# A change to a kernel

A Trainium2 kernel in raw Bass. Each change is traced through the code before it is run; then its result is given, and at the end why.

## The inputs

From the reference program:

~~~python
kernel_name = 'mk_conv_preact_d1_conv_nchw256_e9570a'
_drawn_inputs = setup_inputs
def setup_inputs(seed: int = 0):
    np.random.seed(seed)
    _w = jnp.asarray
    def _rec_inputs():
        import jax
        import jax.numpy as jnp
        _gk = jax.random.key(seed)
        x = -7.109e-05 + 0.9999 * jax.random.normal(jax.random.fold_in(_gk, 1), (16, 256, 128, 128), jnp.float32)
        return x
    x = _rec_inputs()
    def _L0_conv_setup():
        import jax, jax.numpy as jnp
        import numpy as np
        POS_IDX = np.array([0, 2, 4, 10, 14, 20, 22, 24])
        NEG_IDX = np.array([6, 7, 8, 11, 13, 16, 17, 18])
        def _build_rpdc_kernel(weight):
            C = weight.shape[0]
            w = weight.reshape(C, 1, 9)
            tap = w[:, :, 1:]
            buf = jnp.zeros((C, 1, 25), dtype=weight.dtype)
            buf = buf.at[:, :, POS_IDX].set(tap)
            buf = buf.at[:, :, NEG_IDX].set(-tap)
            return buf.reshape(C, 1, 5, 5)
        key = jax.random.key(seed)
        kx, kw = jax.random.split(key)
        x = jax.random.normal(kx, (16, 256, 128, 128), dtype=jnp.float32)
        weight = jax.random.normal(kw, (256, 1, 3, 3), dtype=jnp.float32) * 0.1
        return {'x': x, 'weight': weight}
    _L0_conv_all = _L0_conv_setup()
    _L0_conv_in = {k: v for k, v in _L0_conv_all.items() if k in ('weight', )}
    del _L0_conv_all
    return {
        "x": x,
        "L0_conv_weight": _L0_conv_in["weight"],
    }
def setup_inputs(seed=0):
    import zlib
    import numpy as np
    out = dict(_drawn_inputs(seed))
    spreads = {}
    factors = {}
    for name, (base, spread) in spreads.items():
        noise = np.random.default_rng([zlib.crc32(name.encode()), seed]).standard_normal(out[name].shape)
        drawn = base * np.exp(spread * noise) if base else spread * noise
        out[name] = jnp.asarray(drawn.astype(out[name].dtype))
    for name, factor in factors.items():
        out[name] = (out[name] * factor).astype(out[name].dtype)
    return out
~~~

## The kernel

This version passes the check below. Lines that stand in the diff are not repeated here, as marked.

~~~python
from contextlib import ExitStack
import numpy as np
# ... lines 3 to 46 stand in the diff
        def sb(name, shape, dt=F32):
# ... lines 48 to 460 stand in the diff
        m[:, wi, max(0, wi - 2 * HALO):min(OUTW, wi + 1)] = 1.0
    return m.reshape(P, -1)
def kernel(x, L0_conv_weight):
    import numpy as _np
    import concourse.bacc as _bacc
    from concourse import mybir as _mybir
    from concourse.bass_utils import run_bass_kernel_spmd as _run
    nc = _bacc.Bacc("TRN2", target_bir_lowering=False, num_devices=1)
    arrays = {
        "x_dram": _np.ascontiguousarray(x),
        "taps_dram": _np.ascontiguousarray(_np.asarray(L0_conv_weight).reshape(-1, TAPS + 1)[:, 1:].T),
        "tap_select_dram": tap_selection(),
        "band_mask_dram": band_positions(),
    }
    args = [nc.dram_tensor(n, a.shape, _mybir.dt.from_np(a.dtype), kind="ExternalInput").ap()
            for n, a in arrays.items()]
    out = nc.dram_tensor("out_dram", arrays["x_dram"].shape, _mybir.dt.float32, kind="ExternalOutput").ap()
    preact_conv(nc, *args, out)
    r = _run(nc, [arrays], core_ids=[0])
    return r.results[0]["out_dram"]
~~~

## The check

Each version is built for the chip and then run in the instruction-level simulator with its race detector on. The run must end, and the outputs must be finite and agree with the reference within bounds. A version can fail by a data race, a semaphore race, a deadlock, NaN or inf, wrong values, a read of memory that it has not written, or a refusal by the build. The simulator fills memory that was never written with NaN and refuses most reads of bytes that still belong to an earlier tile.

## Change 1, to the kernel above

~~~diff
--- before.py
+++ after.py
@@ -3,44 +3,41 @@
 import concourse.bass as bass
 from concourse import mybir
 F32 = mybir.dt.float32
-F32R = mybir.dt.float32r
 ALU = mybir.AluOpType
 ACT = mybir.ActivationFunctionType
 P = 128
 BLK = 32
 QR = P // BLK
+HP = P // 2
 HALO = 2
 OUTW = BLK - 2 * HALO
 TAPS = 8
 PERIOD = 5
-DH = 5
-DIAGS = DH + QR - 1
+DIAGS = 5 + QR - 1
+NJ = DIAGS * PERIOD
 CG = 8
 QB = 4
 SLOTS = 4
 PAIRS = CG // 2
 RING = 4
-AHEAD = 3
-BANKS = 2
 EPS = 1e-5
 POS = [0, 2, 4, 10, 14, 20, 22, 24]
 NEG = [6, 7, 8, 11, 13, 16, 17, 18]
-SCALE_STEPS = ["inverse", "square", "ratio", "scale"]
-def after(t, step):
-    return t * len(SCALE_STEPS) + (SCALE_STEPS.index(step) + 1)
+QUADRANTS = (0, 2, 1, 3)
+EVENT = 2
 def preact_conv(nc, x, taps, tap_select, band_mask, out):
     B, C, H, W = x.shape
     G = C // CG
     assert H == P and B // QB == SLOTS
     NBLK = -(-W // OUTW)
     WP = NBLK * OUTW
-    GAP = WP - W
     ROWS = QB * NBLK
     IS = BLK + 2
     HALF = ROWS // 2 * BLK
     REPS = -(-OUTW // PERIOD)
-    NJ = DH * PERIOD
     N_ALL = CG * H * W
+    IMG = CG * WP
+    ULEN = QB * IMG + 2 * HALO
     x_q = x.rearrange("(k b) (g c) (i q) w -> g k b q i c w", b=QB, c=CG, q=QR)
     out_q = out.rearrange("(k b) (g c) (i q) w -> g k b q i c w", b=QB, c=CG, q=QR)
     with ExitStack() as ctx:
@@ -48,413 +45,366 @@
             return ctx.enter_context(nc.sbuf_tensor(name, shape, dt))
         def sem(name):
             return ctx.enter_context(nc.semaphore(name))
-        SLOT = CG * QB * WP + 2 * HALO
-        xt = sb("xt", [P, SLOTS, SLOT])
-        patches = sb("patches", [P, 2, 2 * ROWS, IS])
-        hi = sb("hi", [P, RING, 2 * ROWS, IS], F32R)
-        lo = sb("lo", [P, RING, 2 * ROWS, IS], F32R)
+        xt = sb("xt", [P, SLOTS, QB, CG, WP])
+        u = sb("u", [P, 2, ULEN])
+        patches = sb("patches", [P, RING, 2 * ROWS, IS])
         z = sb("z", [P, 2, QB, CG // 2 * NBLK, BLK])
-        bands = sb("bands", [P, CG, 2, 3 * QR, BLK], F32R)
+        bands = sb("bands", [P, CG, 3 * QR, BLK])
         periods = sb("periods", [P, C, NJ])
-        per_hi = sb("per_hi", [P, CG, DIAGS * PERIOD], F32R)
-        per_lo = sb("per_lo", [P, CG, DIAGS * PERIOD], F32R)
         mask = sb("mask", [P, REPS * PERIOD])
         ones = sb("ones", [P, P])
         eps = sb("eps", [P, 1])
+        spare = sb("spare", [P, 1])
         sums = sb("sums", [P, 2, 2, QB])
-        mean = sb("mean", [P, SLOTS, QB])
-        var = sb("var", [P, QB])
+        minus_mean = sb("minus_mean", [P, SLOTS, QB])
         root = sb("root", [P, QB])
         inverse = sb("inverse", [P, QB])
-        square = sb("square", [P, QB])
-        ratio = sb("ratio", [P, QB])
-        spare = sb("spare", [P, 1])
-        scale = sb("scale", [P, SLOTS, QB])
-        scratch = xt[0:TAPS, SLOTS - 2:SLOTS].rearrange("p k n -> p (k n)")
+        scale = sb("scale", [P, QB])
+        shift = sb("shift", [P, QB])
+        scratch = xt[0:TAPS, SLOTS - 2:SLOTS].rearrange("p k b c w -> p (k b c w)")
         select_t = scratch[:, 0:NJ * P].rearrange("t (j k) -> t j k", j=NJ)
         taps_t = scratch[:, NJ * P:NJ * P + C]
-        conv = ctx.enter_context(nc.psum_tensor("conv", [P, BANKS, 2, 512], F32))
+        conv = ctx.enter_context(nc.psum_tensor("conv", [P, 2, 2, 512], F32))
         totals = ctx.enter_context(nc.psum_tensor("totals", [P, 512 // QB, QB], F32))
+        stat = ctx.enter_context(nc.psum_tensor("stat", [P, 512 // QB, QB], F32))
         unused = ctx.enter_context(nc.psum_tensor("unused", [P, CG, W], F32))
-        loaded = [sem(f"loaded{k}") for k in range(SLOTS)]
-        stored = sem("stored")
+        var, mean_p, half_p, ratio_p = (stat[:, j, :] for j in range(4))
+        loaded = [[sem(f"loaded{k}_{b}") for b in range(QB)] for k in range(SLOTS)]
+        stored = [sem(f"stored{b}") for b in range(QB)]
         consts_in = sem("consts_in")
         ones_set = sem("ones_set")
         zeros_set = sem("zeros_set")
+        bands_zeroed = sem("bands_zeroed")
         period_made = sem("period_made")
         period_kept = sem("period_kept")
-        per_hi_made = sem("per_hi_made")
-        per_lo_made = sem("per_lo_made")
-        band_hi_made = sem("band_hi_made")
-        band_lo_made = sem("band_lo_made")
+        band_made = sem("band_made")
         sum_made = sem("sum_made")
-        d2_made = sem("d2_made")
+        square_made = sem("square_made")
         totals_made = sem("totals_made")
         mean_made = sem("mean_made")
         root_made = sem("root_made")
-        scale_step = sem("scale_step")
-        border_set = sem("border_set")
+        inverse_made = sem("inverse_made")
+        half_made = sem("half_made")
+        ratio_made = sem("ratio_made")
+        scale_made = sem("scale_made")
+        shift_made = sem("shift_made")
+        u_made = sem("u_made")
         patches_made = sem("patches_made")
-        ends_set = sem("ends_set")
-        hi_made = sem("hi_made")
-        lo_made = sem("lo_made")
         conv_made = sem("conv_made")
-        bank_free = sem("bank_free")
+        z_made = sem("z_made")
         added = sem("added")
-        def x_cols(k, first, n):
-            at = xt[:, k, HALO + first:HALO + first + 1]
-            return bass.AP(tensor=at.tensor, offset=at.offset, ap=[at.ap[0], [CG * WP, QB], [WP, CG], [1, n]])
-        def slot_image(k, b):
-            return x_cols(k, 0, W)[:, b]
-        def bands_of(c, part):
-            return bands[:, c, part, QR - HALO:QR - HALO + DIAGS, 0:REPS * PERIOD].rearrange("p e (a r) -> p e a r", r=PERIOD)
-        def repeated(v):
-            return v.rearrange("p (e r) -> p e r", r=PERIOD).unsqueeze(2).broadcast_to([P, DIAGS, REPS, PERIOD])
-        def mask_of():
-            return mask[:, :].rearrange("p (a r) -> p a r", r=PERIOD).unsqueeze(1)\
-                .broadcast_to([P, DIAGS, REPS, PERIOD])
-        periods_g = periods[:, :, :].rearrange("p (g c) j -> p g c j", c=CG)
+        def image(k, b):
+            return xt[:, k, b, :, 0:W]
+        def u_image(buf, b):
+            at = u[:, buf, b * IMG + HALO:(b + 1) * IMG + HALO]
+            return at.rearrange("p (c w) -> p c w", w=WP)[:, :, 0:W]
         block = ctx.enter_context(nc.Block())
         @block.sync
         def _(sp):
-            def load(g, k):
-                for b in range(QB):
-                    for q in range(QR):
-                        sp.dma_start(slot_image(k, b)[q * BLK:(q + 1) * BLK], x_q[g, k, b, q])\
-                            .then_inc(loaded[k], 16)
-            def store(g, k):
+            def load(g, k, b):
+                for q in QUADRANTS:
+                    sp.dma_start(image(k, b)[q * BLK:(q + 1) * BLK], x_q[g, k, b, q])\
+                        .then_inc(loaded[k][b], 16)
+            def store(g, k, b):
                 t = g * SLOTS + k
-                for b in range(QB):
-                    sp.wait_ge(added, (t * 2 + 1) * QB + b + 1)
-                    for q in range(QR):
-                        sp.dma_start(out_q[g, k, b, q], slot_image(k, b)[q * BLK:(q + 1) * BLK])\
-                            .then_inc(stored, 16)
-                sp.wait_ge(stored, (t * 16 + 16) * QB * QR)
+                sp.wait_ge(added, (t * 2 + 1) * QB + b + 1)
+                for q in QUADRANTS:
+                    sp.dma_start(out_q[g, k, b, q], image(k, b)[q * BLK:(q + 1) * BLK])\
+                        .then_inc(stored[b], 16)
+            def reload(g, k, b):
+                sp.wait_ge(stored[b], (g * SLOTS + k + 1) * 16 * QR)
+                load(g + 1, k, b)
             sp.dma_start(select_t, tap_select).then_inc(consts_in, 16)
             sp.dma_start(taps_t, taps).then_inc(consts_in, 16)
             sp.dma_start(mask[:, :], band_mask).then_inc(consts_in, 16)
             for k in range(SLOTS):
                 if k == SLOTS - 2:
                     sp.wait_ge(period_made, NJ)
-                load(0, k)
+                for b in range(QB):
+                    load(0, k, b)
             with sp.Fori(0, G - 1) as g:
                 for k in range(SLOTS):
-                    store(g, k)
-                    load(g + 1, k)
+                    store(g, k, 0)
+                    store(g, k, 1)
+                    reload(g, k, 0)
+                    store(g, k, 2)
+                    reload(g, k, 1)
+                    store(g, k, 3)
+                    reload(g, k, 2)
+                    reload(g, k, 3)
             for k in range(SLOTS):
-                store(G - 1, k)
+                for b in range(QB):
+                    store(G - 1, k, b)
+            for b in range(QB):
+                sp.wait_ge(stored[b], G * SLOTS * 16 * QR)
         @block.tensor
         def _(pe):
-            pe.wait_ge(consts_in, 48)
-            for j in range(NJ):
-                if j >= 2 * BANKS:
-                    pe.wait_ge(period_kept, j - 2 * BANKS + 1)
-                nc.tensor.matmul(conv[:, j // 2 % BANKS, j % 2, 0:C], select_t[:, j, :], taps_t,
-                                 start=True, stop=True).then_inc(period_made, 1)
-            pe.wait_ge(ones_set, 2)
-            def total(k, what):
-                nc.tensor.matmul(totals[:, what, :], ones[:, :], sums[:, k % 2, what, :], start=True, stop=True)\
+            def pair_of(k, c):
+                return patches[:, (k * PAIRS + c // 2) % RING].rearrange("p (b n) i -> p b n i", b=QB)
+            def above(k, c, half, start, stop):
+                return nc.tensor.matmul(
+                    conv[:, c % 2, half, 0:HALF], bands[HP:P, c, 2 * QR:3 * QR, :],
+                    pair_of(k, c)[HP:P, half * 2:half * 2 + 2, c % 2 * NBLK:(c % 2 + 1) * NBLK, 0:BLK],
+                    start=start, stop=stop)
+            def below(k, c, half, start, stop):
+                return nc.tensor.matmul(
+                    conv[:, c % 2, half, 0:HALF], bands[0:HP, c, 0:QR, :],
+                    pair_of(k, c)[0:HP, half * 2:half * 2 + 2, c % 2 * NBLK:(c % 2 + 1) * NBLK, 2:2 + BLK],
+                    start=start, stop=stop)
+            def centre(k, c, half):
+                return nc.tensor.matmul(
+                    conv[:, c % 2, half, 0:HALF], bands[:, c, QR:2 * QR, :],
+                    pair_of(k, c)[:, half * 2:half * 2 + 2, c % 2 * NBLK:(c % 2 + 1) * NBLK, 1:1 + BLK],
+                    start=False, stop=False)
+            def begin(t, k, c, g, fresh):
+                if k == 0:
+                    pe.wait_ge(band_made, g * CG + c + 1)
+                if c % 2 == 0:
+                    pe.wait_ge(patches_made, t * PAIRS + c // 2 + 1)
+                if not fresh:
+                    pe.wait_ge(z_made, t * CG + c - 1)
+                below(k, c, 0, True, False)
+                above(k, c, 1, True, False)
+            def finish(k, c):
+                below(k, c, 1, False, True)
+                above(k, c, 0, False, True).then_inc(conv_made, 1)
+            def total(e, what):
+                nc.tensor.matmul(totals[:, what, :], ones[:, :], sums[:, e % 2, what, :], start=True, stop=True)\
                     .then_inc(totals_made, 1)
             def quads(g, first, last):
                 for k in range(SLOTS):
                     t = g * SLOTS + k
                     for c in range(CG):
-                        if k == 0:
-                            pe.wait_ge(band_hi_made, g * CG + c + 1)
-                            pe.wait_ge(band_lo_made, g * CG + c + 1)
-                        if c % 2 == 0:
-                            pe.wait_ge(lo_made, t * PAIRS + c // 2 + 1)
-                        pe.wait_ge(bank_free, t * CG + c + 1)
-                        n = 0
-                        for shift in (1, 0, -1):
-                            e = QR * (1 - shift)
-                            for part, moving in ((0, hi), (0, lo), (1, hi)):
-                                pair = moving[:, (k * PAIRS + c // 2) % RING].rearrange(
-                                    "p (b n) i -> p b n i", b=QB)
-                                for half in range(2):
-                                    mm = nc.tensor.matmul(
-                                        conv[:, c % BANKS, half, 0:HALF],
-                                        bands[:, c, part, e:e + QR, :],
-                                        pair[:, half * (QB // 2):(half + 1) * (QB // 2),
-                                             c % 2 * NBLK:(c % 2 + 1) * NBLK, 1 + shift:1 + shift + BLK],
-                                        start=(n == 0), stop=(n == 8))
-                                n += 1
-                        mm.then_inc(conv_made, 1)
-                        if c == 0:
-                            pe.wait_ge(d2_made, t * QB + QB)
-                            if last and k + 1 >= SLOTS:
+                        if not (first and k == 0 and c == 0):
+                            finish((k if c else k - 1) % SLOTS, (c - 1) % CG)
+                        begin(t, k, c, g, first and k == 0 and c < 2)
+                        for half in range(2):
+                            centre(k, c, half)
+                        if c == EVENT and not (last and k == SLOTS - 1):
+                            pe.wait_ge(square_made, (t + 2) * QB)
+                            if last and k == SLOTS - 2:
                                 total(k, slice(0, 1))
                             else:
-                                pe.wait_ge(sum_made, (t + 1) * QB + QB)
+                                pe.wait_ge(sum_made, (t + 3) * QB)
                                 total(k, slice(0, 2))
+            pe.wait_ge(consts_in, 48)
+            for j in range(NJ):
+                if j >= 4 and j % 2 == 0:
+                    pe.wait_ge(period_kept, j // 2 - 1)
+                nc.tensor.matmul(conv[:, j // 2 % 2, 0, j % 2 * C:(j % 2 + 1) * C], select_t[:, j, :], taps_t,
+                                 start=True, stop=True).then_inc(period_made, 1)
+            pe.wait_ge(ones_set, 2)
             pe.wait_ge(sum_made, QB)
-            total(-1, slice(1, 2))
+            total(0, slice(1, 2))
+            pe.wait_ge(square_made, QB)
+            pe.wait_ge(sum_made, 2 * QB)
+            total(1, slice(0, 2))
+            pe.wait_ge(period_kept, NJ // 2)
             quads(0, True, False)
             with pe.Fori(1, G - 1) as g:
                 quads(g, False, False)
             quads(G - 1, False, True)
+            finish(SLOTS - 1, CG - 1)
         @block.scalar
         def _(act):
-            def sum_x(t, g, k, images):
-                act.wait_ge(loaded[k % SLOTS], (g * 16 + 16) * QB * QR)
-                for b in images:
-                    if b > 0:
-                        act.wait_ge(sum_made, t * QB + b)
-                    elif not isinstance(t, int) or t > 0:
-                        act.wait_ge(d2_made, t * QB)
-                    nc.scalar.activation(unused[:, :, :], slot_image(k % SLOTS, b), ACT.Identity,
-                                         accum_out=sums[:, (k - 1) % 2, 1, b:b + 1]).then_inc(sum_made, 1)
+            def sum_x(t, g, k, b):
+                act.wait_ge(loaded[k % SLOTS][b], (g * 16 + 16) * QR)
+                if not isinstance(t, int) or t >= 2:
+                    act.wait_ge(totals_made, t - 1)
+                if b > 0:
+                    act.wait_ge(sum_made, t * QB + b)
+                elif not isinstance(t, int) or t > 0:
+                    act.wait_ge(square_made, t * QB)
+                nc.scalar.activation(unused[:, :, :], image(k % SLOTS, b), ACT.Identity,
+                                     accum_out=sums[:, k % 2, 1, b:b + 1]).then_inc(sum_made, 1)
             def make_mean(t, k):
                 act.wait_ge(totals_made, t + 1)
-                nc.scalar.activation(mean[:, k % SLOTS, :], totals[:, 1, :], ACT.Identity, scale=1.0 / N_ALL)\
+                nc.scalar.activation(minus_mean[:, k % SLOTS, :], totals[:, 1, :], ACT.Identity, scale=-1.0 / N_ALL)\
                     .then_inc(mean_made, 1)
-            def set_border(t, k):
-                act.wait_ge(mean_made, t + 1)
-                m = mean[:, k % SLOTS, :].unsqueeze(2).unsqueeze(3)
-                nc.scalar.activation(x_cols(k % SLOTS, W, GAP), m.broadcast_to([P, QB, CG, GAP]), ACT.Identity)\
-                    .then_inc(border_set, 1)
-                act.wait_ge(border_set, t * 2 + 1)
-                nc.scalar.activation(x_cols(k % SLOTS, -HALO, HALO)[:, :, 0:1], m.broadcast_to([P, QB, 1, HALO]),
-                                     ACT.Identity).then_inc(border_set, 1)
-            def squares(t, k, images):
-                act.wait_ge(mean_made, t + 1)
-                for b in images:
-                    if b > 0:
-                        act.wait_ge(d2_made, t * QB + b)
-                    nc.scalar.activation(unused[:, :, :], slot_image(k % SLOTS, b), ACT.Square,
-                                         bias=mean[:, k % SLOTS, b:b + 1], scale=-1.0,
-                                         accum_out=sums[:, k % 2, 0, b:b + 1]).then_inc(d2_made, 1)
-            def take_root(t, first):
+            def squares(t, k, b):
+                if b > 0:
+                    act.wait_ge(square_made, t * QB + b)
+                else:
+                    act.wait_ge(mean_made, t + 1)
+                    act.wait_ge(sum_made, t * QB + QB)
+                nc.scalar.activation(unused[:, :, :], image(k % SLOTS, b), ACT.Square,
+                                     bias=minus_mean[:, k % SLOTS, b:b + 1],
+                                     accum_out=sums[:, (k - 1) % 2, 0, b:b + 1]).then_inc(square_made, 1)
+            def take_root(t, k):
                 act.wait_ge(totals_made, t + 2)
-                if not first:
-                    act.wait_ge(scale_step, after(t - 1, "scale"))
-                nc.scalar.activation(var[:, :], totals[:, 0, :], ACT.Identity, bias=eps[:, :], scale=1.0 / N_ALL)\
+                if not isinstance(t, int) or t >= 1:
+                    act.wait_ge(shift_made, t)
+                nc.scalar.activation(var, totals[:, 0, :], ACT.Identity, bias=eps[:, :], scale=1.0 / N_ALL)\
                     .then_inc(root_made, 1)
+                nc.scalar.activation(mean_p, minus_mean[:, k % SLOTS, :], ACT.Identity).then_inc(root_made, 1)
                 nc.scalar.activation(root[:, :], totals[:, 0, :], ACT.Sqrt, bias=eps[:, :], scale=1.0 / N_ALL)\
                     .then_inc(root_made, 1)
-            def ends(n, buffer, k, quad):
-                if not isinstance(n, int) or n >= 2:
-                    act.wait_ge(lo_made, n - 1)
-                act.wait_ge(mean_made, quad + 1)
-                m = mean[:, k % SLOTS, :].unsqueeze(2).unsqueeze(3).broadcast_to([P, QB, 2 * NBLK, 2])
-                v = patches[:, buffer].rearrange("p (b n) i -> p b n i", b=QB)
-                nc.scalar.activation(v[:, :, :, 0:IS:IS - 1], m, ACT.Identity).then_inc(ends_set, 1)
-            def split_hi(n, slot, quad):
-                if slot % PAIRS < 2:
-                    ends(n, slot % PAIRS, slot // PAIRS, quad)
-                    act.wait_ge(ends_set, quad * 2 + slot % PAIRS + 1)
-                act.wait_ge(patches_made, n + 1)
-                if not isinstance(n, int) or n >= RING:
-                    act.wait_ge(bank_free, (n - RING) * 2 + 2 + BANKS)
-                nc.scalar.activation(hi[:, slot % RING], patches[:, slot % 2], ACT.Identity).then_inc(hi_made, 1)
-            def round_periods(g):
-                if not isinstance(g, int) or g >= 1:
-                    act.wait_ge(band_hi_made, g * CG)
-                    act.wait_ge(per_lo_made, g * QR)
-                for q in range(QR):
-                    part = slice(q * BLK, (q + 1) * BLK)
-                    nc.scalar.activation(per_hi[part, :, q * PERIOD:q * PERIOD + NJ], periods_g[part, g],
-                                         ACT.Identity).then_inc(per_hi_made, 1)
-            def quads(g, first, last):
+            def normalize(t, k, b):
+                act.wait_ge(shift_made, t + 1)
+                if not isinstance(t, int) or t >= 2:
+                    act.wait_ge(patches_made, (t - 1) * PAIRS)
+                nc.scalar.activation(u_image(k % 2, b), image(k % SLOTS, b), ACT.Identity,
+                                     scale=scale[:, b:b + 1], bias=shift[:, b:b + 1]).then_inc(u_made, 1)
+            def after_event(t, g, k, left):
+                if left >= 1:
+                    take_root(t + 1, k + 1)
+                if left >= 2:
+                    make_mean(t + 2, k + 2)
+                    squares(t + 2, k + 2, 0)
+                    squares(t + 2, k + 2, 1)
+                if left >= 1:
+                    for b in range(QB):
+                        normalize(t + 1, k + 1, b)
+                if left >= 2:
+                    squares(t + 2, k + 2, 2)
+                    squares(t + 2, k + 2, 3)
+                if left >= 3:
+                    for b in range(QB):
+                        sum_x(t + 3, g + (k + 3) // SLOTS, k + 3, b)
+            def quads(g, last):
                 nc.scalar.activation(spare[:, :], ones[:, 0:1], ACT.Sqrt)
                 for k in range(SLOTS):
-                    t = g * SLOTS + k
-                    ahead = not (last and k + 1 >= SLOTS)
-                    for p in range(PAIRS):
-                        if not (last and k * PAIRS + p + AHEAD >= SLOTS * PAIRS):
-                            split_hi(t * PAIRS + p + AHEAD, k * PAIRS + p + AHEAD, t + (p + AHEAD) // PAIRS)
-                        half = range(p % 2 * (QB // 2), (p % 2 + 1) * (QB // 2))
-                        if p == 0:
-                            take_root(t, first and k == 0)
-                        if p == 0 and ahead:
-                            make_mean(t + 1, k + 1)
-                            set_border(t + 1, k + 1)
-                        if p < 2 and ahead:
-                            squares(t + 1, k + 1, half)
-                        if p >= 2 and not (last and k + 2 >= SLOTS):
-                            sum_x(t + 2, g + (k + 2) // SLOTS, k + 2, half)
-                    if k == SLOTS - 2 and not last:
-                        round_periods(g + 1)
-            sum_x(0, 0, 0, range(QB))
-            act.wait_ge(zeros_set, SLOTS + 3)
-            act.wait_ge(period_kept, NJ)
-            round_periods(0)
+                    after_event(g * SLOTS + k, g, k, SLOTS - 1 - k if last else SLOTS)
             act.wait_ge(ones_set, 2)
+            nc.scalar.activation(spare[:, :], ones[:, 0:1], ACT.Sqrt)
+            for b in range(QB):
+                sum_x(0, 0, 0, b)
             make_mean(0, 0)
-            set_border(0, 0)
-            split_hi(0, 0, 0)
-            squares(0, 0, range(QB))
-            for n in range(1, AHEAD):
-                split_hi(n, n, 0)
-            sum_x(1, 0, 1, range(QB))
-            quads(0, True, False)
-            with act.Fori(1, G - 1) as g:
-                quads(g, False, False)
-            quads(G - 1, False, True)
+            for b in range(QB):
+                squares(0, 0, b)
+            for b in range(QB):
+                sum_x(1, 0, 1, b)
+            after_event(-1, -1, -1, SLOTS)
+            with act.Fori(0, G - 1) as g:
+                quads(g, False)
+            quads(G - 1, True)
         @block.gpsimd
         def _(pool):
-            nc.gpsimd.memset(bands[:, :, :, :, :].bitcast(F32), 0.0).then_inc(zeros_set, 1)
-            for k in range(SLOTS - 2):
-                nc.gpsimd.memset(xt[:, k, CG * QB * WP:], 0.0).then_inc(zeros_set, 1)
-            nc.gpsimd.memset(per_hi[:, :, :].bitcast(F32), 0.0).then_inc(zeros_set, 1)
-            nc.gpsimd.memset(per_lo[:, :, :].bitcast(F32), 0.0).then_inc(zeros_set, 1)
-            def rest_of_periods(g):
-                if not isinstance(g, int) or g >= 1:
-                    pool.wait_ge(band_lo_made, g * CG)
-                    pool.wait_ge(lo_made, (g * SLOTS - 1) * PAIRS + AHEAD)
-                for q in range(QR):
-                    if q > 0:
-                        pool.wait_ge(per_lo_made, g * QR + q)
-                    pool.wait_ge(per_hi_made, g * QR + q + 1)
-                    part, at = slice(q * BLK, (q + 1) * BLK), slice(q * PERIOD, q * PERIOD + NJ)
-                    nc.gpsimd.tensor_tensor(per_lo[part, :, at], periods_g[part, g],
-                                            per_hi[part, :, at].bitcast(F32), ALU.subtract)\
-                        .then_inc(per_lo_made, 1)
-            def band_lo(g, c):
-                pool.wait_ge(per_lo_made, g * QR + QR)
-                nc.gpsimd.tensor_tensor(bands_of(c, 1), mask_of(), repeated(per_lo[:, c, :].bitcast(F32)),
-                                        ALU.mult).then_inc(band_lo_made, 1)
-            def rest(n, slot):
-                pool.wait_ge(hi_made, n + 1)
-                nc.gpsimd.tensor_tensor(lo[:, slot % RING], patches[:, slot % 2],
-                                        hi[:, slot % RING].bitcast(F32), ALU.subtract).then_inc(lo_made, 1)
+            nc.gpsimd.memset(bands[:, :, :, :], 0.0).then_inc(bands_zeroed, 1)
+            def band(g, c):
+                made = bands[:, c, QR - HALO:QR - HALO + DIAGS, 0:REPS * PERIOD].rearrange(
+                    "p e (a r) -> p e a r", r=PERIOD)
+                weights = periods[:, :, :].rearrange("p (g c) j -> p g c j", c=CG)[:, g, c, :].rearrange(
+                    "p (e r) -> p e r", r=PERIOD).unsqueeze(2).broadcast_to([P, DIAGS, REPS, PERIOD])
+                where = mask[:, :].rearrange("p (a r) -> p a r", r=PERIOD).unsqueeze(1).broadcast_to(
+                    [P, DIAGS, REPS, PERIOD])
+                nc.gpsimd.tensor_tensor(made, where, weights, ALU.mult).then_inc(band_made, 1)
+            def add(t, k, half, b):
+                pool.wait_ge(z_made, t * CG + (half + 1) * (CG // 2))
+                result = xt[:, k, b, half * (CG // 2):(half + 1) * (CG // 2), :].rearrange(
+                    "p c (n w) -> p (c n) w", w=OUTW)
+                nc.gpsimd.tensor_tensor(result, result, z[:, half, b, :, 0:OUTW], ALU.add).then_inc(added, 1)
             def quads(g, first, last):
                 for k in range(SLOTS):
                     t = g * SLOTS + k
+                    if not (first and k == 0):
+                        for b in range(QB):
+                            add(t - 1, (k - 1) % SLOTS, 1, b)
+                    if k == 0 and not first:
+                        for c in range(CG // 2, CG):
+                            pool.wait_ge(conv_made, (t - 1) * CG + c + 1)
+                            band(g, c)
+                    for b in range(QB):
+                        add(t, k, 0, b)
                     if k == SLOTS - 1 and not last:
-                        rest_of_periods(g + 1)
-                        pool.wait_ge(per_lo_made, (g + 2) * QR)
-                    for p in range(PAIRS):
-                        n, slot = t * PAIRS + p + AHEAD, k * PAIRS + p + AHEAD
-                        if not (last and slot >= SLOTS * PAIRS):
-                            rest(n, slot)
-                        if k == SLOTS - 1 and not last and p > 0:
-                            pool.wait_ge(conv_made, t * CG + 2 * p)
-                            band_lo(g + 1, 2 * p - 2)
-                            band_lo(g + 1, 2 * p - 1)
-                        if k == 0 and p == 0 and not first:
-                            pool.wait_ge(conv_made, t * CG)
-                            band_lo(g, CG - 2)
-                            band_lo(g, CG - 1)
+                        for c in range(CG // 2):
+                            pool.wait_ge(conv_made, t * CG + c + 1)
+                            band(g + 1, c)
             pool.wait_ge(consts_in, 48)
-            pool.wait_ge(period_made, NJ)
-            for k in range(SLOTS - 2, SLOTS):
-                nc.gpsimd.memset(xt[:, k, CG * QB * WP:], 0.0).then_inc(zeros_set, 1)
-            pool.wait_ge(zeros_set, SLOTS + 3)
-            rest_of_periods(0)
-            band_lo(0, 0)
-            band_lo(0, 1)
-            rest(0, 0)
-            for c in range(2, CG):
-                band_lo(0, c)
-            for n in range(1, AHEAD):
-                rest(n, n)
+            pool.wait_ge(period_kept, NJ // 2)
+            pool.wait_ge(bands_zeroed, 1)
+            for c in range(CG):
+                band(0, c)
+            pool.wait_ge(zeros_set, 5)
             quads(0, True, False)
             with pool.Fori(1, G - 1) as g:
                 quads(g, False, False)
             quads(G - 1, False, True)
+            for b in range(QB):
+                add(G * SLOTS - 1, SLOTS - 1, 1, b)
         @block.vector
         def _(dve):
-            def scale_of(t, k, step):
-                if step == "inverse":
-                    dve.wait_ge(root_made, t * 2 + 2)
-                    nc.vector.reciprocal(inverse[:, :], root[:, :]).then_inc(scale_step, 1)
-                if step == "square":
-                    dve.wait_ge(scale_step, after(t, "inverse"))
-                    nc.vector.scalar_tensor_tensor(out=square[:, :], in0=inverse[:, :], scalar=-0.5, in1=inverse[:, :],
-                                                   op0=ALU.mult, op1=ALU.mult).then_inc(scale_step, 1)
-                if step == "ratio":
-                    dve.wait_ge(scale_step, after(t, "square"))
-                    nc.vector.tensor_tensor(ratio[:, :], square[:, :], var[:, :], ALU.mult).then_inc(scale_step, 1)
-                if step == "scale":
-                    dve.wait_ge(scale_step, after(t, "ratio"))
-                    nc.vector.scalar_tensor_tensor(out=scale[:, k % SLOTS, :], in0=ratio[:, :], scalar=1.5,
-                                                   in1=inverse[:, :], op0=ALU.add, op1=ALU.mult)\
-                        .then_inc(scale_step, 1)
-            def to_patches(n, slot, quad):
-                k, c = slot // PAIRS % SLOTS, slot % PAIRS * 2
-                if not isinstance(n, int) or n >= 2:
-                    dve.wait_ge(lo_made, n - 1)
-                dve.wait_ge(border_set, quad * 2 + 2)
-                first = xt[:, k, c * WP:c * WP + 1]
+            def scale_of(t):
+                dve.wait_ge(root_made, t * 3 + 3)
+                nc.vector.reciprocal(inverse[:, :], root[:, :]).then_inc(inverse_made, 1)
+                dve.wait_ge(inverse_made, t + 1)
+                nc.vector.scalar_tensor_tensor(out=half_p, in0=var, scalar=-0.5, in1=inverse[:, :],
+                                               op0=ALU.mult, op1=ALU.mult).then_inc(half_made, 1)
+                dve.wait_ge(half_made, t + 1)
+                nc.vector.tensor_tensor(ratio_p, half_p, inverse[:, :], ALU.mult).then_inc(ratio_made, 1)
+                dve.wait_ge(ratio_made, t + 1)
+                nc.vector.scalar_tensor_tensor(out=scale[:, :], in0=ratio_p, scalar=1.5, in1=inverse[:, :],
+                                               op0=ALU.add, op1=ALU.mult).then_inc(scale_made, 1)
+                dve.wait_ge(scale_made, t + 1)
+                nc.vector.tensor_tensor(shift[:, :], mean_p, scale[:, :], ALU.mult).then_inc(shift_made, 1)
+            def to_patches(n, slot, t, k, p):
+                if not isinstance(n, int) or n >= RING:
+                    dve.wait_ge(conv_made, (n - RING) * 2 + 2)
+                if p == 0:
+                    dve.wait_ge(u_made, t * QB + QB)
+                first = u[:, k % 2, p * 2 * WP:p * 2 * WP + 1]
                 src = bass.AP(tensor=first.tensor, offset=first.offset,
-                              ap=[first.ap[0], [CG * WP, QB], [OUTW, 2 * NBLK], [1, BLK]])
-                nc.vector.transpose(patches[:, slot % 2, :, 1:1 + BLK], src).then_inc(patches_made, 1)
+                              ap=[first.ap[0], [IMG, QB], [OUTW, 2 * NBLK], [1, BLK]])
+                nc.vector.transpose(patches[:, slot % RING, :, 1:1 + BLK], src).then_inc(patches_made, 1)
             def from_patches(t, k, c, first):
                 dve.wait_ge(conv_made, t * CG + c + 1)
                 if c == 0 and not (first and k == 0):
-                    dve.wait_ge(added, (t * 2 - 1) * QB)
+                    dve.wait_ge(added, t * 2 * QB - QB)
                 if c == CG // 2 and not (first and k == 0):
                     dve.wait_ge(added, t * 2 * QB)
                 at = c % (CG // 2) * NBLK
-                dst = z[:, c // (CG // 2), :, at:at + NBLK, :]
-                nc.vector.transpose(dst, conv[:, c % BANKS, :, 0:HALF]).then_inc(bank_free, 1)
-            def add(t, k, half, b):
-                if half == 0 and b == 0:
-                    dve.wait_ge(scale_step, after(t, "scale"))
-                dve.wait_ge(bank_free, t * CG + (half + 1) * (CG // 2) + BANKS)
-                at = (b * CG + half * (CG // 2)) * WP + HALO
-                result = xt[:, k, at:at + CG // 2 * WP].rearrange("p (n w) -> p n w", w=OUTW)
-                nc.vector.scalar_tensor_tensor(out=result, in0=z[:, half, b, :, 0:OUTW], scalar=scale[:, k, b:b + 1],
-                                               in1=result, op0=ALU.mult, op1=ALU.add).then_inc(added, 1)
-            def band_hi(g, c):
-                dve.wait_ge(per_hi_made, g * QR + QR)
-                nc.vector.tensor_tensor(bands_of(c, 0), mask_of(), repeated(per_hi[:, c, :].bitcast(F32)), ALU.mult)\
-                    .then_inc(band_hi_made, 1)
+                nc.vector.transpose(z[:, c // (CG // 2), :, at:at + NBLK, :], conv[:, c % 2, :, 0:HALF])\
+                    .then_inc(z_made, 1)
             def quads(g, first, last):
                 for k in range(SLOTS):
                     t = g * SLOTS + k
+                    end = last and k == SLOTS - 1
                     for c in range(CG):
-                        if c % 2 == 0 and not (last and k * PAIRS + c // 2 + AHEAD >= SLOTS * PAIRS):
-                            to_patches(t * PAIRS + c // 2 + AHEAD, k * PAIRS + c // 2 + AHEAD,
-                                       t + (c // 2 + AHEAD) // PAIRS)
                         from_patches(t, k, c, first)
-                        if c == 3:
-                            scale_of(t, k, "square")
-                        if k == SLOTS - 1 and not last:
-                            band_hi(g + 1, c)
-                        if c % 2 == 1:
-                            for b in (c % (CG // 2) - 1, c % (CG // 2)):
-                                if c >= CG // 2:
-                                    add(t, k, 0, b)
-                                elif not (first and k == 0):
-                                    add(t - 1, (k - 1) % SLOTS, 1, b)
-                        if c == 2:
-                            scale_of(t, k, "inverse")
-                        if c == 3:
-                            scale_of(t, k, "ratio")
-                        if c == 4:
-                            scale_of(t, k, "scale")
-                if last:
-                    for b in range(QB):
-                        add(t, k, 1, b)
+                        if c == EVENT and not end:
+                            scale_of(t + 1)
+                        if c % 2 == 0 and not (end and c == CG - 2):
+                            p = c // 2 + 1
+                            to_patches(t * PAIRS + p, k * PAIRS + p, t + p // PAIRS, k + p // PAIRS, p % PAIRS)
             nc.vector.memset(ones[:, :], 1.0).then_inc(ones_set, 1)
             nc.vector.memset(eps[:, :], EPS).then_inc(ones_set, 1)
+            first = u[:, :, HALO + W:HALO + W + 1]
+            nc.vector.memset(bass.AP(tensor=first.tensor, offset=first.offset,
+                                     ap=[first.ap[0], [ULEN, 2], [WP, QB * CG], [1, WP - W]]), 0.0)\
+                .then_inc(zeros_set, 1)
+            nc.vector.memset(bass.AP(tensor=u[:, 0, 0:1].tensor, offset=u[:, 0, 0:1].offset,
+                                     ap=[first.ap[0], [ULEN, 2], [ULEN - HALO, 2], [1, HALO]]), 0.0)\
+                .then_inc(zeros_set, 1)
+            nc.vector.memset(patches[:, :, :, 0:IS:IS - 1], 0.0).then_inc(zeros_set, 1)
+            nc.vector.memset(xt[:, 0:SLOTS - 2, :, :, W:WP], 0.0).then_inc(zeros_set, 1)
             dve.wait_ge(consts_in, 48)
-            for j in range(NJ):
-                dve.wait_ge(period_made, j + 1)
-                nc.vector.tensor_copy(periods[:, :, j], conv[:, j // 2 % BANKS, j % 2, 0:C]).then_inc(period_kept, 1)
-            dve.wait_ge(zeros_set, SLOTS + 3)
-            for c in range(CG):
-                band_hi(0, c)
-            for n in range(AHEAD):
-                to_patches(n, n, 0)
-            dve.sem_inc(bank_free, BANKS)
+            for j in range(0, NJ, 2):
+                dve.wait_ge(period_made, j + 2)
+                made = conv[:, j // 2 % 2, 0, :].rearrange("p (j c) -> p c j", j=2)
+                nc.vector.tensor_copy(periods[:, :, j:j + 2], made).then_inc(period_kept, 1)
+            nc.vector.memset(xt[:, SLOTS - 2:SLOTS, :, :, W:WP], 0.0).then_inc(zeros_set, 1)
+            scale_of(0)
+            dve.wait_ge(zeros_set, 5)
+            to_patches(0, 0, 0, 0, 0)
             quads(0, True, False)
             with dve.Fori(1, G - 1) as g:
                 quads(g, False, False)
             quads(G - 1, False, True)
 def tap_selection():
-    s = np.zeros((TAPS, DH, PERIOD, QR, BLK), np.float32)
-    for d in range(DH):
+    s = np.zeros((TAPS, DIAGS, PERIOD, QR, BLK), np.float32)
+    for e in range(DIAGS):
         for r in range(PERIOD):
-            for wi in range(BLK):
-                at = 5 * (DH - 1 - d) + (wi - r) % PERIOD
-                if at in POS:
-                    s[POS.index(at), d, r, :, wi] = 1.0
-                if at in NEG:
-                    s[NEG.index(at), d, r, :, wi] = -1.0
-    return s.reshape(TAPS, DH * PERIOD, P)
+            for q in range(QR):
+                d = e - q
+                if not 0 <= d < 5:
+                    continue
+                for wi in range(BLK):
+                    at = 5 * (4 - d) + (wi - r) % PERIOD
+                    if at in POS:
+                        s[POS.index(at), e, r, q, wi] = 1.0
+                    if at in NEG:
+                        s[NEG.index(at), e, r, q, wi] = -1.0
+    return s.reshape(TAPS, NJ, P)
 def band_positions():
     m = np.zeros((QR, BLK, -(-OUTW // PERIOD) * PERIOD), np.float32)
     for wi in range(BLK):
~~~

### Trace

1. The hunks, in order.
 - Constants: F32R, DH, AHEAD, BANKS and the scale-step table go; HP=64, NJ=40, QUADRANTS and EVENT=2 come.
 - Buffers: `xt` becomes [P,4,QB,CG,WP]; `u` [P,2,ULEN] is new; `patches` has 4 slots; `hi`, `lo`, `per_hi`, `per_lo` go; `bands` loses its part axis and is F32; `stat` is a new PSUM tensor.
 - Semaphores: `loaded[k][b]`, `stored[b]`, `square_made`, `u_made`, `z_made`, `band_made` and others.
 - sync: per-image store and reload. tensor: row-half matmuls, with `finish` deferred one channel. scalar: normalization into `u`. gpsimd: bands and adds. vector: scale chain, transposes.
 - `tap_selection` gains the diagonal index e, with d=e-q.

2. Sizes. OUTW=28, W=128, NBLK=5, WP=140, ROWS=20, IS=34, HALF=320, REPS=6, G=32, IMG=1120, ULEN=4484. Bytes per partition: xt 4·4480·4=71680; u 35872; patches 4·40·34·4=21760; z 2·4·20·32·4=20480; bands 8·12·32·4=12288; periods 256·40·4=40960; mask 120; ones 512; the rest about 250. The total is about 203,900, against about 208 KiB. The margin is about 9 KiB. PSUM: conv 4 banks, totals 1, stat 1, unused 8·128·4=4096 bytes, 2 banks. That is 8 of 8.

3. Scratch: `xt[0:8, 2:4]` gives 8960 floats. select_t needs 40·128=5120 and taps 256, so both stay in slot 2 and 896 floats of slot 3. The load of slot 2 waits `period_made>=40`, so all select matmuls have read it. The slot 2..3 pad memset by DVE follows `period_made` 40 in its loop. It touches only columns 128..139, and the loads only 0..127. Pads of slots 0..1 do not overlap scratch.

4. Period matmuls. Pair j//2 uses conv bank j//2%2, half 0, columns 0..255 and 256..511, exactly 512 floats. For even j≥4 the wait is `period_kept >= j//2-1`; j=4 needs one copy, of pair 0, in the same bank. Odd j: DVE copies only after j+2, so neither matmul of a pair races a copy. The second `start=True` clears bits of the whole bank, but each group is one matmul, so data stays.

5. Do the first tensor products collide with copies? `pe.wait_ge(period_kept, NJ//2)` precedes quads. Half 0 of both banks is then free. Closed.

6. PSUM accumulation groups. For channel c, `below(half 0, start)` covers rows 0:64, contraction K=64, output M=128 partitions (QR·BLK). `above(half 1, start)` is on bank (c%2,1). Then the centre matmuls add with start=False; `finish` adds below to half 1 with stop and above to half 0 with stop. Each bank has one group of three, each covering all 128 outputs. Between begin(c) and finish(c) the order is begin(c), centre(c), perhaps total, then finish(c) at the next iteration before begin(c+1). No other start lands in that bank. The two row tiles (0 and 64) adjacent in issue: finish is below(half 1), above(half 0), then begin below(c+1, half 0 of the other bank), above(half 1). Consecutive 64-row matmuls always use different banks: finish above writes (c%2,0), next below writes ((c+1)%2,0). finish below(c, half 1) versus begin above(c+1, half 1): different c%2. Across tiles in one bank: begin below(c,0) at row tile 0 and finish above(c,0) at row tile 64 are separated by the two full-array centres. The overlap the skill page on PSUM warns about, different row tiles in one bank, is thereby kept apart: a full-array centre shares row groups with both.

7. Does `conv_made` on the last `above` cover half 1's `below`? The Trainium skill on TensorE states that matmuls start and complete in program order, so it does.

8. Band geometry. Output is out[m]=sum over K of bands[K, e-block, m]. The old shift 1 used e=0 and moving at 2:2+BLK; below uses 0:QR with 2:. Shift -1 used e=8 and 0:BLK; above uses 2·QR. The first band slots filled are 2..9. In block e0, nonzero slots 2,3 for e0=0, meaning diagonals e=0,1. Diagonal e is nonzero only for q with 0≤e-q<5, so e=0 gives q=0 and e=1 gives q=0,1, that is partitions 0..63. For block 8, slots 8,9 are e=6,7: e=6 has q≥2, e=7 has q=3, partitions 64..127. The halves lose nothing. In band columns 30,31 and zeros elsewhere, the memset covers them. The old placement of per_hi at q·PERIOD reproduces d=e-q. Old tap selection has the same `5*(DH-1-d)` = 5(4-d). Closed.

9. Non-split fp32 matmuls are legal; lhsT is [64,4,32] and the moving free count is 2·5·32=320. Both operands start at partition 0 or 64.

10. u contents. Image b, channel c sits at 2+b·1120+c·140. The source block n of channel pair p starts at b·1120+2p·140+28n, 32 wide, hence two columns of halo left. Its last read: b=3, p=3, n=9: 3360+840+252+32=4484=ULEN. Zeros: pad memset from 130 at steps 140, 32 times, width 12: last ends 130+4340+12=4482; the ends memset writes 0..1 and 4482..4483. Steps ULEN-HALO=4482 agree. Everything is written. Normalization writes only 128 columns, so pads stay zero. Zero borders replace mean borders after normalization, so the values agree.

11. patches ends: columns 0 and 33 zeroed once; transposes write 1..32. DVE waits `zeros_set` 5 before the first transpose: memsets are pad, ends, patches, xt 0..1, xt 2..3, five. PE waits on `patches_made`, which follows that wait. gpsimd waits 5 before adds.

12. Statistics. sum_x(t) writes sums[:,t%2,1]; squares(t) writes sums[:, (t-1)%2, 0]. total(e) reads sums[e%2]: column 1 of element e, and column 0 of e+1... For e=0 only the sum slot is used: mean of quad 0. total(1,0:2) reads sums[1,0]=squares of 0 ((0-1)%2=1), and sums of 1. Inside quads(t): after c==2 it waits squares (t+2)·4, which is quads 0..t+1, sums (t+3)·4, quads 0..t+2, and total(k) reads sums[k%2]: squares of t+1 at index t%2, sums of t+2 at t%2. Parity agrees. At k=2 of the last group only squares are taken. `totals_made` in events: initial 2, then one per quad but the last. make_mean(t) waits t+1; take_root(t) waits t+2. For t=1: 3, given by event t=0. Agreed.

13. Overwrite of totals: event t writes totals after squares of t+1 done, which follow make_mean(t+1) and, for take_root(t) reads, earlier on ACT in order. Squares completing on ACT's FIFO say the earlier reads are done: square_made(t+1) b=0 waits mean_made, and take_root(t)'s `root_made` precedes make_mean(t+1) on the same queue. In-order completion of one engine covers it. sum_x(t) rewriting sums[t%2] waits `totals_made` t-1: the read of sum t-2 is total index t-2, the (t-1)th. Correct. squares(t) rewriting sums[(t-1)%2,0] was last read by total t-1 (squares t-2), count t; make_mean waits t+1. Closed.

14. Does the sum_x semaphore wait on loaded count hold? Four quadrant DMAs give 64 per group; the wait is (g·16+16)·4=64(g+1). Reload issues after stored and only when prior uses ended: squares, normalize precede the add chain. Stored[b] per quad 64; `(g*SLOTS+k+1)*64`. Every earlier store on it was waited in the preceding reload, so no ambiguous count. In the tail, stores for k=0..3 run without intermediate waits on `stored`; only the final total is awaited.

15. stat bank: ACT writes var, mean_p after `shift_made >= t`; DVE reads after `root_made` 3t+3 and itself writes half_p, ratio_p. `scale_of` in0=var PSUM with in1 SBUF: one PSUM input each, shift too. scale rewritten by scale_of(t) while normalize(t-1) reads it: root_made(t) is issued after normalize(t-1) on ACT, in FIFO order. `inverse` is a DVE-only buffer; its next writer waits through root and shift. shift = -mean·scale, bias. Rsqrt refinement: inverse·(1.5-0.5·var·inverse²). Good.

16. u reuse: normalize(t) waits `patches_made >= (t-1)*4`, that is all of quad t-2. to_patches waits u_made t·4+4. patches slot reuse waits conv_made (n-4)·2+2: both channels of pair n-4. `z_made` waits before begin: t·8+c-1 means channel c-2 evacuated from the bank. DVE order: at c=0, from_patches(0), which needs finish(0), which PE issues before begin(1). Then to_patches(p=1) feeds c=2; begin(1) needs no more of `z_made` than t·8+0. At c=2 DVE runs from_patches(2), which needs finish(2) at iteration 3, after total is issued. Then scale_of(t+1) needs root, which needs the event's total, needing squares t+1 and sums t+2, produced by ACT before its after_event. At c=6, to_patches p=4 of quad t+1 waits u_made after shift. PE meanwhile runs begin(7) without new patches. No cycle.

17. SP cycle: ACT's sum_x(t+3) waits a load of slot (t+3)%4, which is the reload after quad t-1's store. Its adds half 1 run on gpsimd at the start of quad t, needing z_made t·8, already met. The last stores also require nothing later. sum_x(t+3) is needed by event t+1, later. No cycle. gpsimd at k=0 builds bands 4..7 between adds, each after conv_made of old t-1; conv_made of t-1's channel 7 comes from finish at c=0 of quad t, before begin(0). `begin` waits band_made g·8+1; bands 0..3 of g+1 are built in k=3 after conv_made. Fine.

18. z reuse: DVE channel 0 of t waits added (2t-1)·4, namely half 0 of t-1; channel 4 waits 2t·4, half 1 of t-1. add order on gpsimd is half 1 of t-1 then half 0 of t: count after t-1 half 1 is 8t. Store waits (2t+1)·4+b+1, half 1 of t. Agreed. The add writes xt slot pads too: z in pad columns is finite. ACT read xt by normalize(t) before; ordered through u_made, patches, conv, z.

19. The gpsimd add of 4 channels: result "p c (n w) -> p (c n) w" merges c stride 140 and n stride 28, contiguous 5·28=140. z is [P, 20, 28]. Shapes match. ACT writing `unused` from both passes is serialized by the sum and square waits: squares b=0 waits sum_made t·4+4, but sum_x(t+1) is issued after squares. In after_event, squares(t+2) follow sum_x(t+2), and sum_x(t+3) b=0 waits square_made (t+3)·4. Closed.

20. Weighing: no fault found. The riskiest new access is the pair of row-half matmuls on shared banks, closed by the centre pair between `below(k, c, 0, True, False)` and `above(k, c, 0, False, True)`. Second is the long cross-engine wait ring, whose counts agree at first, middle and last trips. The forecast is a pass.

Verdict before the run: it passes the check (chance of passing: 82 in 100).

### Result

The version failed with a data race.

~~~text
PsumBankConflict: PSUM bank conflict (core 0): PE WRITE(conv) and the earlier PE WRITE(conv) both use PSUM bank 1, partitions 0-31, and nothing orders them: the earlier instruction is PE instruction #44 and engine PE is only synchronized with PE instructions through #42. PSUM collision: two Tensor Engine matmuls from different row tiles (stationary operands at SBUF partitions 64 and 0, tiling mode 64x128) write the same PSUM bank quadrant (partitions 0-127 and 0-127) without ordering. The PE array runs different row tiles of one tiling mode concurrently; on trn2 this is NRT error 1004 (PSUM_COLLISION) at 4 or more fp32 columns per matmul and silently wrong sums at 1-2 columns.
Prior Instruction I-1038 :  PE Matmult out=[dt.float32@conv_set+512:[[2048, 128], [1, 320]]] in=[dt.float32@patches_set+348840:[[5440, 64], [340, 2], [34, 5], [1, 32]], dt.float32@bands_set+196864:[[3072, 64], [1, 128]]] start_tensor_calc=True stop_tensor_calc=False tile_size=(64, 128) tile_position=(64, 0) 
Current Instruction I-1041 :  PE Matmult out=[dt.float32@conv_set+512:[[2048, 128], [1, 320]]] in=[dt.float32@patches_set+682:[[5440, 64], [340, 2], [34, 5], [1, 32]], dt.float32@bands_set:[[3072, 64], [1, 128]]] start_tensor_calc=False stop_tensor_calc=True tile_size=(64, 128) tile_position=(0, 0) 
~~~

## Trying a fix

Steps 6 and 20 saw this bank sharing and wrongly held it closed by the centres. After 40 period matmuls and two totals, #43 is `below(k, c, 0, True, False)`, #44 is `above(k, c, 1, True, False)` at SBUF partition 64, #45 and #46 are the centres, and I-1041 is `below(k, c, 1, False, True)` at partition 0, in #44's bank. PE knows its own completions only through #42: queue order does not order two row tiles. The repair tried here is a semaphore from `begin` to `finish`, which keeps the row halves; separate banks are impossible, as all eight are used. One increment on `above` covers #43 too. A different fault stands in `after_event(-1, -1, -1, SLOTS)`: it gives `sum_x` group -1 + (-1 + 3)//4 = -1, so the wait on `loaded[2][b]` is for (-16 + 16)*4 = 0, and slot 2 is read unloaded. Group 0 makes it 64.

~~~diff
--- before.py
+++ after.py
@@ -92,4 +92,5 @@
         patches_made = sem("patches_made")
         conv_made = sem("conv_made")
+        begun = sem("begun")
         z_made = sem("z_made")
         added = sem("added")
@@ -165,6 +166,7 @@
                     pe.wait_ge(z_made, t * CG + c - 1)
                 below(k, c, 0, True, False)
-                above(k, c, 1, True, False)
-            def finish(k, c):
+                above(k, c, 1, True, False).then_inc(begun, 1)
+            def finish(k, c, count):
+                pe.wait_ge(begun, count)
                 below(k, c, 1, False, True)
                 above(k, c, 0, False, True).then_inc(conv_made, 1)
@@ -177,5 +179,5 @@
                     for c in range(CG):
                         if not (first and k == 0 and c == 0):
-                            finish((k if c else k - 1) % SLOTS, (c - 1) % CG)
+                            finish((k if c else k - 1) % SLOTS, (c - 1) % CG, t * CG + c)
                         begin(t, k, c, g, first and k == 0 and c < 2)
                         for half in range(2):
@@ -205,5 +207,5 @@
                 quads(g, False, False)
             quads(G - 1, False, True)
-            finish(SLOTS - 1, CG - 1)
+            finish(SLOTS - 1, CG - 1, G * SLOTS * CG)
         @block.scalar
         def _(act):
@@ -275,5 +277,5 @@
             for b in range(QB):
                 sum_x(1, 0, 1, b)
-            after_event(-1, -1, -1, SLOTS)
+            after_event(-1, 0, -1, SLOTS)
             with act.Fori(0, G - 1) as g:
                 quads(g, False)
~~~

Each `begin` adds one to `begun`, and the `finish` of that channel waits for t*CG + c, ending at 32*4*8 = 1024. The next increment follows that wait, so no count is ambiguous. The next use of a bank is held by `z_made`. The new wait needs only earlier PE work and closes no cycle; `sum_x` of quad 2 now waits for its 64. The remaining risk is a further fault hidden behind the early stop. Chance of passing: 84 in 100.

The patched version passed the check.

The run confirms that the patched version ends with agreeing outputs and no reported race; it was not run on a chip. The wait on `begun` cures the bank fault and keeps the row halves. It makes PE wait on its own earlier work before each `finish`, while the two centres still issue without that wait. The try's "separate banks are impossible" is too strong: all eight banks are taken in the present allotment, but `unused` holds two of them only as a place for discarded outputs, and no other allotment was examined. The change from -1 to 0 in `after_event` went in with it; no run tested either hunk alone.

## Why change 1 failed

The deciding rule is in the message and on the Trainium skill's PSUM page: two different row tiles may not access one bank at the same time, and software must synchronize them. Before the change every convolution matmul used all 128 partitions of `bands`, so there was only one row tile.

For the second fault, a wait for at least 0 is met at once and orders no read after a load.

Harm on a chip from the first fault is unclear. The hazard is real there, while the TensorE page says that matmuls start and complete in program order. Whether two full-array matmuls in between keep these row tiles apart stays open.

The trace in hindsight. Step 6 went wrong: it saw the like pair in half 0 and closed it with "The overlap the skill page on PSUM warns about, different row tiles in one bank, is thereby kept apart: a full-array centre shares row groups with both." It assumed that intervening matmuls give the ordering; the page it cited asks software for synchronization. Listing the waits between `begin` and `finish` for channel 0 would have shown none. Step 20 then rested on the same closure. Step 7's program order covers the order of completion, not this pair's use of the bank.

Step 14 is false at the prologue. It used 64(g+1) without trying g = -1, where the wait is for 0. Passing 0 for `g` in the patched version gives 64. Step 20's "no fault found" and its claim that the counts agree at the first trip miss this prologue call as well. No run reported this second fault: the failing run named only the bank conflict, and the patched version mended both.

To carry over. When a change splits a matmul's contraction over partition ranges, list for each PSUM bank quadrant the writes from different row tiles of one tiling mode (here 0 and 64), and find a semaphore wait, direct or through other engines, or an explicit drain between them; issue order or a full-array matmul in between does not satisfy this check. When a prologue reuses a loop helper with negative indices, put those numbers into its waits.
